# A change to a kernel

A Trainium2 kernel in raw Bass. Each change is traced through the code before it is run; then its result is given, and at the end why.

## The kernel

This version passes the check below. Parts that the changes do not touch are left out, as marked.

~~~python
from contextlib import ExitStack
import concourse.bass as bass
from concourse import mybir
F32 = mybir.dt.float32
F16 = mybir.dt.float16
I32 = mybir.dt.int32
U32 = mybir.dt.uint32
ALU = mybir.AluOpType
ACT = mybir.ActivationFunctionType
AX = mybir.AxisListType.X
EPS = 1e-5
P = 128
S_ADJ = 1024.0
S_W = 64.0
S_X = 2.0
def gnn_moe(nc, x, adj, gnn_w, gnn_b, router_w, router_b, w1, b1, wg, bg, wv, bv, w2, b2, out, rows_dram):
    N, D = x.shape
    E, _, H = w1.shape
    NT = -(-N // P)
    KD, KH = D // P, H // P
    ROW = D + E
    MAXT = (2 * N + E * P) // P
    LIN = MAXT + NT + 3
    C_W1, C_WG, C_WV, C_W2 = 0, KD * H, KD * H + KH * H, KD * H + 2 * KH * H
    C_END = C_W2 + KH * D
    HALF = C_WV
    PIECE = 1024
    assert C_END == 2 * HALF and HALF % PIECE == 0
    PIECES = C_END // PIECE
    CONV0 = 3
    SH = S_X * S_W
    SV = SH * S_W
    H_SB = 4.0 * S_X * S_W
    D_SC = S_ADJ ** -0.5
    OUT_STORES = 16 * NT
    X_PARTS = [(0, 4), (4, N // P)]
    def rows(t):
        return min(P, N - t * P)
    ctx = ExitStack()
    with ctx:
        def sb(name, shape, dt=F32):
            return ctx.enter_context(nc.sbuf_tensor(name, shape, dt))
        def sem(name):
            return ctx.enter_context(nc.semaphore(name))
        bank = [ctx.enter_context(nc.psum_tensor(f"bank{i}", [P, 512], F32)) for i in range(8)]
        ident = sb("ident", [P, P])
        before = sb("before", [P, P], F16)
        ones = sb("ones", [P, P], F16)
# ... lines 49 to 52 left out
        spare = sb("spare", [P, 1])
# ... lines 54 to 94 left out
        seen = sb("seen", [P, NT + 1, E], F16)
# ... lines 96 to 107 left out
        tiles = sb("tiles", [1, E])
        tiles_below = sb("tiles_below", [1, E, E])
        first = sb("first", [1, E])
        skip = sb("skip", [1, E - 1])
        passed = xn1[0:1].rearrange("p s d -> p (s d)")[:, 0:LIN * (E - 1)].rearrange("p (t e) -> p t e", e=E - 1)
        column = sb("column", [1, LIN])
        table = sb("table", [1, 3 * E + 1], I32)
        columns = sb("columns", [1, LIN], I32)
        grid = sb("grid", [P, E * NT])
        is_pad = sb("is_pad", [P, E * NT])
        src = sb("src", [P, E * NT], U32)
        dst = sb("dst", [P, E * NT], U32)
        dst_of = sb("dst_of", [P, LIN], U32)
        w_hi = sb("w_hi", [P, 2, C_END], F16)
        w_lo = sb("w_lo", [P, 2, C_END], F16)
        src_i = sb("src_i", [P, 1], U32)
        dst_i = sb("dst_i", [P, 1], U32)
        gates = sb("gates", [P, LIN, E])
# ... lines 126 to 128 left out
        def view(n, dt=F16):
            w = n * (2 if dt == F32 else 1)
            v = arena[:, used[0]:used[0] + w]
            used[0] += w
            return v.bitcast(F32) if dt == F32 else v
# ... lines 134 to 137 left out
        silu = view(KH * P, F32).rearrange("p (k n) -> p k n", k=KH)
        gated = view(KH * P, F32).rearrange("p (k n) -> p k n", k=KH)
        y_sb = view(D, F32)
        xg = view(ROW, F32)
        gT_hi = view(KH * P).rearrange("p (k n) -> p k n", k=KH)
        gT_lo = view(KH * P).rearrange("p (k n) -> p k n", k=KH)
        x_in = [sem(f"x_in{n}") for n in range(3)]
# ... lines 145 to 150 left out
        consts = sem("consts")
# ... lines 152 to 182 left out
        mask_ready = sem("mask_ready")
        gate_ready = sem("gate_ready")
        rank_psum = sem("rank_psum")
        at_ready = sem("at_ready")
        list_psum = sem("list_psum")
        count_psum = sem("count_psum")
        table_ready = sem("table_ready")
        src_ready = sem("src_ready")
        dst_ready = sem("dst_ready")
        w_zero = sem("w_zero")
        chain = sem("chain")
        w_hi_ready = sem("w_hi_ready")
        w_ready = sem("w_ready")
        first_copied = sem("first_copied")
        src_copied = sem("src_copied")
        dst_kept = sem("dst_kept")
        dst_copied = sem("dst_copied")
        gathered = sem("gathered")
        xg_free = sem("xg_free")
        xT_psum = sem("xT_psum")
        xhi_ready = sem("xhi_ready")
        x_ready = sem("x_ready")
# ... lines 205 to 211 left out
        gated_ready = sem("gated_ready")
# ... lines 213 to 217 left out
        def expert_columns(buf, slot):
            v = buf[:, slot]
            return (v[:, C_W1:C_WG].rearrange("p (k n) -> p k n", k=KD), v[:, C_WG:C_WV].rearrange("p (k n) -> p k n", k=KH),
                    v[:, C_WV:C_W2].rearrange("p (k n) -> p k n", k=KH), v[:, C_W2:C_END].rearrange("p (k n) -> p k n", k=KH))
        def table_at(eng, column, least, most):
            return eng.value_load(table[0:1, bass.ds(column, 1)], min_val=least, max_val=most)
        def expert_pair(eng, pair):
            first_tile = table_at(eng, 2 * pair, 0, MAXT)
            n = [table_at(eng, 2 * pair + (E + slot), 1, NT) for slot in range(2)]
            split_by = [table_at(eng, 2 * pair + (2 * E + slot), 0, MAXT + 2) for slot in range(2)]
            second_tile = nc.s_assert_within(first_tile + n[0], 1, MAXT,
                                             skip_runtime_bounds_check_because="all tiles together are MAXT at most")
            return [(0, 2 * pair, (2 * pair + (E - 1)) % E, first_tile, n[0], split_by[0]),
                    (1, 2 * pair + 1, 2 * pair, second_tile, n[1], split_by[1])]
        @block.sync
        def _(sp):
            for j in range(NT):
                r = rows(j)
                if j >= 4:
                    sp.wait_ge(adj_ready, j - 3)
                sp.dma_start(adj_stage[j % 4][0:r, :], adj[j * P:j * P + r, :]).then_inc(adj_in[j % 4], 16)
            def load_weights(e, g):
                if g == 0:
                    parts = ((w1, C_W1, C_WG), (wg, C_WG, C_WV))
                else:
                    parts = ((wv, C_WV, C_W2), (w2, C_W2, C_END))
                for src, a, b in parts:
                    v = src[bass.ds(e, 1)].rearrange("e (k p) n -> p (e k) n", p=P)
                    sp.dma_start(stage[:, a:b].rearrange("p (k n) -> p k n", k=v.shape[1]), v).then_inc(stage_in[g], 16)
            sp.wait_ge(adj_ready, NT)
            for g in range(2):
                load_weights(0, g)
            for t in range(NT):
                r = rows(t)
                sp.wait_ge(x1_ready, t + 1)
                sp.dma_start(out[t * P:t * P + r, :], x_sb[0:r, t, :]).then_inc(out_written, 16)
                sp.wait_ge(gate_ready, t + 1)
                sp.dma_start(rows_dram[t * P:t * P + r, :], row[0:r, t % 4, :]).then_inc(row_out[t % 4], 16)
            with sp.Fori(1, E) as e:
                for g in range(2):
                    sp.wait_ge(w_ready, 2 * e + (g - 1))
                    load_weights(e, g)
        @block.gpsimd
        def _(pool):
            pool.memset(ident[:], 0.0).then_inc(consts, 1)
            pool.memset(ones[:], 1.0).then_inc(consts, 1)
            pool.memset(eps[:], EPS).then_inc(consts, 1)
            pool.memset(minus_half[:], -0.5).then_inc(consts, 1)
            pool.iota(iota_p[:], [[1, P]], base=0, channel_multiplier=0, allow_small_or_imprecise_dtypes=True).then_inc(consts, 1)
            pool.iota(iota_s[:], [[1, E * NT]], base=0, channel_multiplier=0, allow_small_or_imprecise_dtypes=True).then_inc(consts, 1)
            pool.iota(iota_e[:], [[0, 2], [1, E]], base=0, channel_multiplier=0, allow_small_or_imprecise_dtypes=True).then_inc(consts, 1)
            pool.iota(token1[:], [[P, NT]], base=1, channel_multiplier=1, allow_small_or_imprecise_dtypes=True).then_inc(consts, 1)
            pool.iota(spare[:], [[1, 1]], base=N + 1, channel_multiplier=1, allow_small_or_imprecise_dtypes=True).then_inc(consts, 1)
            pool.memset(below[:], 1.0).then_inc(consts, 1)
            pool.iota(tile_no[:], [[1, LIN]], base=0, channel_multiplier=0, allow_small_or_imprecise_dtypes=True).then_inc(consts, 1)
            pool.wait_ge(consts, 11)
            pool.affine_select(out=ident[:], in_=ident[:], compare_op=ALU.not_equal, fill=1.0, base=0,
                               pattern=[[-1, P]], channel_multiplier=1).then_inc(consts, 1)
            pool.affine_select(out=before[:], in_=ones[:], compare_op=ALU.is_gt, fill=0.0, base=0,
                               pattern=[[1, P]], channel_multiplier=-1).then_inc(consts, 1)
            pool.affine_select(out=below[:], in_=below[:], compare_op=ALU.is_gt, fill=0.0, base=0,
                               pattern=[[1, E], [-1, E]], channel_multiplier=0).then_inc(consts, 1)
            pool.wait_ge(mv_ready, 1)
            pool.tensor_tensor(rstd1[:], mv[:, :, 1], eps[:], ALU.add).then_inc(eps_added, 1)
            pool.wait_ge(eps_added, 1)
            pool.tensor_tensor(rstd1[:], rstd1[:], minus_half[:], ALU.pow).then_inc(rstd1_ready, 1)
            pool.wait_ge(small_in, SMALL)
            for t in range(NT):
                r = rows(t)
                pool.wait_ge(xn1_ready, t + 1)
                pool.tensor_tensor(x_sb[0:r, t, :], x_sb[0:r, t, :], gnn_b_sb[0:r, :], ALU.add).then_inc(xb_ready, 1)
            for w in (w_hi, w_lo):
                pool.memset(w[:, 1, C_W2:C_END].bitcast(F32), 0.0).then_inc(w_zero, 1)
            pool.memset(gates[:, 0, :], 0.0).then_inc(w_zero, 1)
            pool.iota(dst_of[:, 0:1], [[1, 1]], base=N, channel_multiplier=1).then_inc(w_zero, 1)
# ... lines 293 to 307 left out
                                                 w_hi[:, 0, b:b + PIECE // 2], ALU.subtract)
                    if (a + PIECE) % HALF == 0:
                        ins.then_inc(w_ready, 1)
            def gather(c, copied, kept, tile, count):
                pool.tensor_copy(src_i[:], src[:, bass.ds(c, 1)]).then_inc(copied, 1)
                pool.tensor_copy(dst_of[:, bass.ds(tile + 1, 1)], dst[:, bass.ds(c, 1)]).then_inc(kept, 1)
                pool.wait_ge(table_ready, 1)
                pool.wait_ge(copied, count)
                pool.indirect_dma_start(out=xg, out_offset=None, in_=rows_dram,
                                        in_offset=bass.IndirectOffsetOnAxis(ap=src_i[:, 0:1], axis=0)).then_inc(gathered, 16)
            def add_rows(tile1):
                pool.wait_ge(y_ready, tile1 + 1)
                pool.wait_ge(dst_kept, tile1 + 1)
                pool.wait_ge(summed, 16 * tile1 + 16)
                pool.tensor_copy(dst_i[:], dst_of[:, bass.ds(tile1, 1)]).then_inc(dst_copied, 1)
                pool.wait_ge(table_ready, 1)
                pool.wait_ge(dst_copied, tile1 + 1)
                pool.indirect_dma_start(out=out, out_offset=bass.IndirectOffsetOnAxis(ap=dst_i[:, 0:1], axis=0),
                                        in_=y_out[:], in_offset=None, compute_op=ALU.add).then_inc(summed, 16)
            pool.wait_ge(table_ready, 2)
            total = table_at(pool, 3 * E, E, MAXT)
            c0 = pool.value_load(columns[0:1, 0:1], min_val=0, max_val=E * NT - 1)
            pool.wait_ge(src_ready, 1)
            pool.wait_ge(dst_ready, 1)
            pool.wait_ge(w_zero, 4)
            for s in range(4):
                pool.wait_ge(row_out[s], 16 * len(range(s, NT, 4)))
            gather(c0, first_copied, dst_kept, 0, 1)
            pool.wait_ge(out_written, OUT_STORES)
            with pool.Fori(0, total) as i:
                c = pool.value_load(columns[0:1, bass.ds(i + 1, 1)], min_val=0, max_val=E * NT - 1)
                pool.wait_ge(xg_free, i + 1)
                gather(c, src_copied, dst_kept, i + 1, i + 1)
                add_rows(i)
            add_rows(total)
            pool.wait_ge(summed, 16 * total + 32)
            pool.wait_ge(gathered, 16 * total + 16)
        @block.scalar
        def _(act):
            full = (N // P) * P
# ... lines 348 to 355 left out
                act.dma_start(bias_rows[n * E * KH:(n + 1) * E * KH, :], b.rearrange("e (k p) -> (e k) p", p=P)).then_inc(small_in, 16)
            act.dma_start(b2_sb[:], b2.rearrange("e d -> (e d)").partition_broadcast(P).rearrange("p (e d) -> p e d", e=E)).then_inc(small_in, 16)
            act.wait_ge(small_in, SMALL)
            act.wait_ge(consts, 14)
            act.activation(gnn_w_hi[:], gnn_w_sb[:], ACT.Copy, scale=S_W).then_inc(gnn_w_scaled, 1)
            def adj_hi(j):
                r = rows(j)
                act.wait_ge(adj_in[j % 4], 16 * (j // 4 + 1))
                act.activation(adj_split[0:r, 0, j, :], adj_stage[j % 4][0:r, :], ACT.Copy, scale=S_ADJ).then_inc(adj_hi_ready, 1)
            def h_copy(t):
                r = rows(t)
                act.wait_ge(h_psum, t + 1)
                act.activation(h_sb[0:r, t, :], bank[t % 2][0:r, 0:D], ACT.Copy, scale=H_SB / SH).then_inc(h_ready, 1)
# ... lines 369 to 384 left out
            def weights_hi(slot, g, piece):
                a = g * HALF + piece * PIECE
                return act.activation(w_hi[:, slot, a:a + PIECE], stage[:, a:a + PIECE], ACT.Copy, scale=S_W)
            def xT2_copy(t):
                r, s = rows(t), t % 2
                act.wait_ge(xT2_psum, t + 1)
                act.activation(xnT2[:, s, :, 0:r], bank[2][:, 0:KD * P].rearrange("p (k n) -> p k n", k=KD)[:, :, 0:r],
                               ACT.Copy).then_inc(xT2_ready, 1)
            def exps(t):
                r, s = rows(t), t % 2
                act.wait_ge(negm_ready, t + 1)
                act.activation(ex[0:r, s, :], sc[0:r, s, :], ACT.Exp, bias=neg_m[0:r, s:s + 1],
                               accum_out=esum[0:r, s:s + 1]).then_inc(exp_ready, 1)
# ... lines 398 to 409 left out
            def x_hi(i):
                act.wait_ge(xT_psum, i + 1)
                act.activation(xT_hi, bank[7][:, 0:KD * P].rearrange("p (k n) -> p k n", k=KD), ACT.Copy,
                               scale=S_X).then_inc(xhi_ready, 1)
            def weights_hi_group(e, slot, g):
                act.wait_ge(stage_in[g], 32 * e + 64)
                for piece in range(HALF // PIECE):
                    weights_hi(slot, g, piece).then_inc(w_hi_ready, 1)
            def scaled_y(i, e):
                act.wait_ge(table_ready, 1)
                act.wait_ge(y_sb_ready, i + 1)
                act.wait_ge(summed, 16 * i + 16)
                act.activation(y_out[:], y_sb, ACT.Copy, scale=gates[:, bass.ds(i, 1), bass.ds(e, 1)]).then_inc(y_ready, 1)
            def hidden(i, slot):
                for half in range(2):
                    act.wait_ge(hid_psum, 2 * i + (half + 1))
                    for m in (2 * half, 2 * half + 1):
                        ins = act.activation(hT_hi[:, m, :], bank[half][:, (m % 2) * P:(m % 2 + 1) * P], ACT.Identity,
                                             bias=bias_of[:, slot, 0, m:m + 1])
                    ins.then_inc(hid_hi, 1)
                x_hi(i + 1)
            def gated_units(i, slot):
                for f in range(KH + 1):
                    if f < KH:
                        act.wait_ge(gv_psum, KH * i + (f + 1))
                        act.activation(silu[:, f, :], bank[2 + f][:, 0:P], ACT.Silu, scale=1.0 / SV,
                                       bias=bias_of[:, slot, 1, f:f + 1]).then_inc(silu_ready, 1)
                    if f >= 1:
                        act.wait_ge(gated_f32, KH * i + f)
                        act.activation(gT_hi[:, f - 1, :], gated[:, f - 1, :], ACT.Copy,
                                       scale=1.0 / SV).then_inc(gated_hi, 1)
# ... lines 441 to 459 left out
                        with act.If(split_by > 0):
                            weights_hi_group(e, 1 - slot, 1)
                        act.nop()
            scaled_y(table_at(act, 3 * E, E, MAXT), E - 1)
        @block.vector
        def _(dve):
            links = [0]
            def mark(ins):
                links[0] += 1
                ins.then_inc(chain, 1)
                return links[0]
            def after(marked):
                dve.wait_ge(chain, marked)
            dve.memset(y_out[:], 0.0).then_inc(zero_ready, 1)
# ... lines 474 to 492 left out
            def xT1_lo(t):
                r = rows(t)
                dve.wait_ge(xT1_hi, t + 1)
                dve.scalar_tensor_tensor(out=xnT1[:, 1, :, t * P:t * P + r],
                                         in0=bank[2 + t % 2][:, 0:KD * P].rearrange("p (k n) -> p k n", k=KD)[:, :, 0:r],
                                         scalar=S_X, in1=xnT1[:, 0, :, t * P:t * P + r],
                                         op0=ALU.mult, op1=ALU.subtract).then_inc(xT1_ready, 1)
# ... lines 500 to 530 left out
            def weights_lo(slot, g, piece):
                a = g * HALF + piece * PIECE
                return dve.scalar_tensor_tensor(out=w_lo[:, slot, a:a + PIECE], in0=stage[:, a:a + PIECE], scalar=S_W,
                                                in1=w_hi[:, slot, a:a + PIECE], op0=ALU.mult, op1=ALU.subtract)
            def residual(t):
                r, s = rows(t), t % 2
                dve.wait_ge(agg_psum, t + 1)
                dve.wait_ge(xb_ready, t + 1)
                dve.scalar_tensor_tensor(out=x_sb[0:r, t, :], in0=bank[s][0:r, 0:D], scalar=dinv_out[0:r, t:t + 1],
                                         in1=x_sb[0:r, t, :], op0=ALU.mult, op1=ALU.add).then_inc(x1_ready, 1)
            def normalise(t):
                r, s = rows(t), t % 2
                dve.wait_ge(rstd2_ready, t + 1)
                if t >= 4:
                    dve.wait_ge(row_out[t % 4], 16 * (t // 4))
                dve.tensor_scalar(row[0:r, t % 4, 0:D], x_sb[0:r, t, :], mv2[0:r, s, 0:1], rstd2[0:r, s:s + 1],
                                  ALU.subtract, ALU.mult).then_inc(xn2_ready, 1)
            def token_tiles(n, c, p):
# ... lines 549 to 602 left out
                if p >= 0:
                    dve.tensor_scalar(at_p[0:rp, sp_, 1, :], iota_p[0:rp, :], slot_p[0:rp, 1:2], None, ALU.is_equal)
                    for k in range(2):
                        ins = dve.tensor_scalar(at_c[0:rp, sp_, k, :], iota_s[0:rp, :], slot_c[0:rp, k:k + 1],
                                                token1[0:rp, p:p + 1], ALU.is_equal, ALU.mult)
                    ins.then_inc(at_ready, 1)
                if c >= 0:
                    after(c6)
                    dve.scalar_tensor_tensor(out=row[0:rc, c % 4, D:ROW], in0=ex[0:rc, sc_, :], scalar=erec[0:rc, sc_:sc_ + 1],
                                             in1=mask[0:rc, c, :], op0=ALU.mult, op1=ALU.mult).then_inc(gate_ready, 1)
            dve.wait_ge(small_in, SMALL)
            dve.wait_ge(consts, 14)
            for t in range(NT):
                token_tiles(t, t - 2, t - 3)
                normalise(t)
            token_tiles(None, NT - 2, NT - 3)
            token_tiles(None, NT - 1, NT - 2)
            dve.wait_ge(count_psum, 1)
            a1 = mark(dve.tensor_scalar(cnt_i[:], bank[4][0:1, 0:E], float(P - 1), None, ALU.add))
            after(a1)
            a1 = mark(dve.tensor_scalar(cnt_q[:], cnt_i[:], 7, None, ALU.logical_shift_right))
            after(a1)
            a1 = mark(dve.tensor_scalar(tiles[:], cnt_q[:], 1.0, None, ALU.max))
            after(a1)
            a1 = mark(dve.tensor_tensor(tiles_below[:], below[:], tiles[:].unsqueeze(1).to_broadcast([1, E, E]), ALU.mult))
            dve.tensor_copy(table[:, E:2 * E], tiles[:])
            dve.tensor_scalar(skip[:], tiles[:, 0:E - 1], -1.0, float(NT), ALU.mult, ALU.add)
            dve.memset(table[:, 3 * E - 1:3 * E], 0)
            after(a1)
            a1 = mark(dve.tensor_reduce(first[:], tiles_below[:], AX, ALU.add))
            after(a1)
            dve.tensor_copy(table[:, 0:E], first[:])
            dve.tensor_scalar(table[:, 2 * E:3 * E - 1], first[:, 0:E - 1], 2.0, None, ALU.add)
            dve.tensor_tensor(table[:, 3 * E:3 * E + 1], first[:, E - 1:E], tiles[:, E - 1:E], ALU.add).then_inc(table_ready, 1)
            a1 = mark(dve.tensor_tensor(passed, tile_no[:].unsqueeze(2).to_broadcast([1, LIN, E - 1]),
                                        first[:, 1:E].unsqueeze(1).to_broadcast([1, LIN, E - 1]), ALU.is_ge))
            after(a1)
            a1 = mark(dve.tensor_tensor(passed, passed, skip[:].unsqueeze(1).to_broadcast([1, LIN, E - 1]), ALU.mult))
            after(a1)
            a1 = mark(dve.tensor_reduce(column[:], passed, AX, ALU.add))
            after(a1)
            a1 = mark(dve.tensor_tensor(column[:], column[:], tile_no[:], ALU.add))
            after(a1)
            dve.tensor_scalar(columns[:], column[:], float(E * NT - 1), None, ALU.min).then_inc(table_ready, 1)
            token_tiles(None, -1, NT - 1)
            dve.wait_ge(list_psum, NT)
            a1 = mark(dve.tensor_copy(grid[:], bank[5][:, 0:E * NT]))
            for f in range(KH):
                dve.memset(gT_hi[:, f, :], 0.0)
                dve.memset(gT_lo[:, f, :], 0.0).then_inc(gated_ready, 1)
            after(a1)
            dve.tensor_scalar(src[:], grid[:], -1.0, 0.0, ALU.add, ALU.max).then_inc(src_ready, 1)
            a1 = mark(dve.tensor_scalar(is_pad[:], grid[:], 0.0, spare[:, 0:1], ALU.is_equal, ALU.mult))
            after(a1)
            dve.scalar_tensor_tensor(out=dst[:], in0=grid[:], scalar=-1.0, in1=is_pad[:], op0=ALU.add, op1=ALU.add).then_inc(dst_ready, 1)
            def x_lo(i):
                dve.wait_ge(xhi_ready, i + 1)
                dve.scalar_tensor_tensor(out=xT_lo, in0=bank[7][:, 0:KD * P].rearrange("p (k n) -> p k n", k=KD), scalar=S_X,
                                         in1=xT_hi, op0=ALU.mult, op1=ALU.subtract).then_inc(x_ready, 1)
                dve.tensor_copy(gates[:, bass.ds(i + 1, 1), :], xg[:, D:ROW].unsqueeze(1)).then_inc(xg_free, 1)
            def weights_lo_group(e, slot, g):
                n = HALF // PIECE
                if g == 0:
                    after_e = nc.s_assert_within(e + 1, 1, E - 1, skip_runtime_bounds_check_because="it runs where an expert follows")
                    dve.tensor_copy(bias_of[:, slot], biases[:, :, bass.ds(after_e, 1), :].rearrange("p b e k -> p b (e k)"))
                for piece in range(n):
                    dve.wait_ge(w_hi_ready, 2 * n * e + (2 * n + g * n + piece + 1))
                    ins = weights_lo(slot, g, piece)
                ins.then_inc(w_ready, 1)
            def finish_y(i, e):
                dve.wait_ge(y_psum, i + 1)
                dve.scalar_tensor_tensor(out=y_sb, in0=bank[6][:, 0:D], scalar=1.0 / S_W,
                                         in1=b2_sb[:, bass.ds(e, 1), :].rearrange("p e d -> p (e d)"),
                                         op0=ALU.mult, op1=ALU.add).then_inc(y_sb_ready, 1)
            def hidden(i, slot, e_before):
                for half in range(2):
                    dve.wait_ge(hid_hi, 2 * i + (half + 1))
                    for m in (2 * half, 2 * half + 1):
                        ins = dve.scalar_tensor_tensor(out=hT_lo[:, m, :], in0=bank[half][:, (m % 2) * P:(m % 2 + 1) * P],
                                                       scalar=bias_of[:, slot, 0, m:m + 1], in1=hT_hi[:, m, :],
                                                       op0=ALU.add, op1=ALU.subtract)
                    ins.then_inc(hid_ready, 1)
                x_lo(i + 1)
                finish_y(i, e_before)
            def gated_units(i, slot):
                for f in range(KH + 1):
                    if f < KH:
                        dve.wait_ge(silu_ready, KH * i + (f + 1))
                        dve.scalar_tensor_tensor(out=gated[:, f, :], in0=bank[2 + f][:, P:2 * P], scalar=bias_of[:, slot, 2, f:f + 1],
                                                 in1=silu[:, f, :], op0=ALU.add, op1=ALU.mult).then_inc(gated_f32, 1)
                    if f >= 1:
                        dve.wait_ge(gated_hi, KH * i + f)
                        dve.scalar_tensor_tensor(out=gT_lo[:, f - 1, :], in0=gated[:, f - 1, :], scalar=1.0 / SV,
                                                 in1=gT_hi[:, f - 1, :], op0=ALU.mult, op1=ALU.subtract).then_inc(gated_ready, 1)
            dve.wait_ge(gathered, 16)
            x_lo(0)
            with dve.Fori(0, E // 2) as pair:
                for slot, e, e_before, t0, n, split_by in expert_pair(dve, pair):
# ... lines 701 to 712 left out
                        with dve.If(split_by > 0):
                            weights_lo_group(e, 1 - slot, 1)
                        dve.nop()
            finish_y(table_at(dve, 3 * E, E, MAXT), E - 1)
        @block.tensor
        def _(pe):
            def three(o, a_hi, a_lo, b_hi, b_lo, start, stop):
                pe.matmul(o, a_hi, b_hi, start=start, stop=False, skip_group_check=True)
                pe.matmul(o, a_hi, b_lo, start=False, stop=False, skip_group_check=True)
                return pe.matmul(o, a_lo, b_hi, start=False, stop=stop, skip_group_check=True)
            pe.wait_ge(consts, 14)
            pe.wait_ge(small_in, SMALL)
            nb = 3 * E * KH
            pe.transpose(bank[7][:, 0:nb], bias_rows[:, :], ident[0:nb, 0:nb]).then_inc(bias_T, 1)
            def xT1(t):
                r = rows(t)
                pe.wait_ge(xn1_ready, t + 1)
                if t >= 2:
                    pe.wait_ge(xT1_ready, t - 1)
                for k in range(KD):
                    ins = pe.transpose(bank[2 + t % 2][:, k * P:k * P + r], xn1[0:r, t % 2, k * P:(k + 1) * P], ident[0:r, 0:r])
                ins.then_inc(xT1_psum, 1)
            def h_rows(t):
                r = rows(t)
                pe.wait_ge(xT1_ready, t + 1)
                if t == 0:
                    pe.wait_ge(dve_consts, 1)
                if t >= 2:
                    pe.wait_ge(h_ready, t - 1)
                for k in range(KD):
                    ins = three(bank[t % 2][0:r, 0:D], xnT1[:, 0, k, t * P:t * P + r], xnT1[:, 1, k, t * P:t * P + r],
                                gnn_w_hi[:, k, :], gnn_w_lo[:, k, :], k == 0, k == KD - 1)
                ins.then_inc(h_psum, 1)
            def degrees(j):
                rj = rows(j)
                pe.wait_ge(adj_ready, j + 1)
                for t in range(NT):
                    r = rows(t)
                    for part in range(2):
                        ins = pe.matmul(bank[6][0:r, t:t + 1], adj_split[0:rj, part, j, t * P:t * P + r], ones[0:rj, 0:1],
                                        start=(j == 0 and t == 0 and part == 0), stop=(j == NT - 1 and part == 1), skip_group_check=True)
                return ins
# ... lines 755 to 774 left out
            def xT2(t):
                r, s = rows(t), t % 2
                pe.wait_ge(xn2_ready, t + 1)
                if t >= 1:
                    pe.wait_ge(xT2_ready, t)
                for k in range(KD):
                    ins = pe.transpose(bank[2][:, k * P:k * P + r], row[0:r, t % 4, k * P:(k + 1) * P], ident[0:r, 0:r])
                ins.then_inc(xT2_psum, 1)
            def score(t):
                r, s = rows(t), t % 2
                pe.wait_ge(xT2_ready, t + 1)
                if t >= 1:
                    pe.wait_ge(negm_ready, t)
                for k in range(KD):
                    ins = pe.matmul(bank[3][0:r, 0:E], xnT2[:, s, k, 0:r], router_w_sb[:, k, :], start=(k == 0), stop=(k == KD - 1))
                ins.then_inc(score_psum, 1)
            def ranks(t):
                r = rows(t)
                pe.wait_ge(mask_ready, t + 1)
                if 1 <= t < NT - 1:
                    pe.wait_ge(at_ready, t)
                pe.matmul(bank[4][0:r, 0:E], before[0:r, 0:r], mask[0:r, t, :], start=True, stop=False)
                pe.matmul(bank[4][0:r, 0:E], ones[:, 0:r], seen[:, t, :], start=False, stop=True).then_inc(rank_psum, 1)
            def listing(t):
                r, s = rows(t), t % 2
                pe.wait_ge(at_ready, t + 1)
                for k in range(2):
                    ins = pe.matmul(bank[5][:, 0:E * NT], at_p[0:r, s, k, :], at_c[0:r, s, k, :],
                                    start=(t == 0 and k == 0), stop=(t == NT - 1 and k == 1), skip_group_check=True)
                ins.then_inc(list_psum, 1)
            for t in range(NT + 2):
                if t < NT:
# ... lines 807 to 819 left out
            score(NT - 1)
            ranks(NT - 2)
            listing(NT - 3)
            pe.wait_ge(mask_ready, NT)
            pe.wait_ge(at_ready, NT - 1)
            pe.matmul(bank[4][:, 0:E], ones[:, :], seen[:, NT, :], start=True, stop=True).then_inc(count_psum, 1)
            pe.wait_ge(table_ready, 1)
            ranks(NT - 1)
            listing(NT - 2)
            listing(NT - 1)
            def xT(i):
                pe.wait_ge(gathered, 16 * i + 16)
                for k in range(KD):
                    ins = pe.transpose(bank[7][:, k * P:(k + 1) * P], xg[:, k * P:(k + 1) * P], ident[:, :])
                ins.then_inc(xT_psum, 1)
            pe.wait_ge(bias_ready, 1)
            pe.wait_ge(w_zero, 4)
            xT(0)
            def output_layer(i, slot):
                w2_h, w2_l = expert_columns(w_hi, slot)[3], expert_columns(w_lo, slot)[3]
                for f in range(KH):
                    pe.wait_ge(gated_ready, KH * i + (f + 1))
                    ins = three(bank[6][:, 0:D], gT_hi[:, f, :], gT_lo[:, f, :], w2_h[:, f, :], w2_l[:, f, :],
                                f == 0, f == KH - 1)
                ins.then_inc(y_psum, 1)
            def expert_tile(i, e, slot, slot_before):
                w1_h, wg_h, wv_h, _ = expert_columns(w_hi, slot)
                w1_l, wg_l, wv_l, _ = expert_columns(w_lo, slot)
                pe.wait_ge(w_ready, 2 * e + 2)
                pe.wait_ge(x_ready, i + 1)
                for half in range(2):
                    for m in (2 * half, 2 * half + 1):
                        for k in range(KD):
                            c = slice(m * P, (m + 1) * P)
                            ins = three(bank[half][:, (m % 2) * P:(m % 2 + 1) * P], w1_h[:, k, c], w1_l[:, k, c],
                                        xT_hi[:, k, :], xT_lo[:, k, :], m % 2 == 0 and k == 0, k == KD - 1)
                    ins.then_inc(hid_psum, 1)
                xT(i + 1)
                output_layer(i, slot_before)
                def gate_value(f, k):
                    c = slice(f * P, (f + 1) * P)
                    three(bank[2 + f][:, 0:P], wg_h[:, k, c], wg_l[:, k, c], hT_hi[:, k, :], hT_lo[:, k, :], k == 0, k == KH - 1)
                    return three(bank[2 + f][:, P:2 * P], wv_h[:, k, c], wv_l[:, k, c], hT_hi[:, k, :], hT_lo[:, k, :],
                                 False, k == KH - 1)
                pe.wait_ge(hid_ready, 2 * i + 1)
                for k in range(2):
                    for f in range(KH):
                        gate_value(f, k)
                pe.wait_ge(hid_ready, 2 * i + 2)
                for f in range(KH):
                    for k in range(2, KH):
                        ins = gate_value(f, k)
                    ins.then_inc(gv_psum, 1)
# ... lines 873 to 876 left out
                        with pe.Fori(t0 + 1, t0 + n) as i:
                            expert_tile(i, e, slot, slot)
                        pe.nop()
            output_layer(table_at(pe, 3 * E, E, MAXT), (E - 1) % 2)
SMALL = 16 * 8
_INS = ["x", "adj", "L0_gnn_weight", "L0_gnn_bias", "L0_ffn_router_w", "L0_ffn_router_b", "L0_ffn_w1", "L0_ffn_b1",
        "L0_ffn_wg", "L0_ffn_bg", "L0_ffn_wv", "L0_ffn_bv", "L0_ffn_w2", "L0_ffn_b2"]
def kernel(**inputs):
# ... lines 885 to 890 left out
    for name in _INS:
        a = _np.ascontiguousarray(inputs[name])
        arrays[f"in_{name}"] = a
        args.append(nc.dram_tensor(f"in_{name}", a.shape, _mybir.dt.from_np(a.dtype), kind="ExternalInput").ap())
    n, d = inputs["x"].shape
    e = inputs["L0_ffn_b1"].shape[0]
    args.append(nc.dram_tensor("out", (n + P, d), _mybir.dt.float32, kind="ExternalOutput").ap())
    args.append(nc.dram_tensor("rows", (n, d + e), _mybir.dt.float32, kind="Internal").ap())
# ... lines 899 to 902 left out
~~~

## The check

Each version is built for the chip and then run in the instruction-level simulator with its race detector on. The run must end, and the outputs must be finite and agree with the reference within bounds. A version can fail by a data race, a semaphore race, a deadlock, NaN or inf, wrong values, a read of memory that it has not written, or a refusal by the build. The simulator fills memory that was never written with NaN and refuses most reads of bytes that still belong to an earlier tile.

## Change 1, to the kernel above

~~~diff
--- before.py
+++ after.py
@@ -111,7 +111,9 @@
         skip = sb("skip", [1, E - 1])
         passed = xn1[0:1].rearrange("p s d -> p (s d)")[:, 0:LIN * (E - 1)].rearrange("p (t e) -> p t e", e=E - 1)
         column = sb("column", [1, LIN])
-        table = sb("table", [1, 3 * E + 1], I32)
+        follows = sb("follows", [1, E // 2])
+        parts = sb("parts", [1, E // 2])
+        table = sb("table", [1, E // 2 + 1], I32)
         columns = sb("columns", [1, LIN], I32)
         grid = sb("grid", [P, E * NT])
         is_pad = sb("is_pad", [P, E * NT])
@@ -138,6 +140,7 @@
         silu = view(KH * P, F32).rearrange("p (k n) -> p k n", k=KH)
         gated = view(KH * P, F32).rearrange("p (k n) -> p k n", k=KH)
         y_sb = view(D, F32)
+        landing = view(ROW, F32)
         xg = view(ROW, F32)
         gT_hi = view(KH * P).rearrange("p (k n) -> p k n", k=KH)
         gT_lo = view(KH * P).rearrange("p (k n) -> p k n", k=KH)
@@ -198,7 +201,7 @@
         dst_kept = sem("dst_kept")
         dst_copied = sem("dst_copied")
         gathered = sem("gathered")
-        xg_free = sem("xg_free")
+        xg_ready = sem("xg_ready")
         xT_psum = sem("xT_psum")
         xhi_ready = sem("xhi_ready")
         x_ready = sem("x_ready")
@@ -219,16 +222,18 @@
             v = buf[:, slot]
             return (v[:, C_W1:C_WG].rearrange("p (k n) -> p k n", k=KD), v[:, C_WG:C_WV].rearrange("p (k n) -> p k n", k=KH),
                     v[:, C_WV:C_W2].rearrange("p (k n) -> p k n", k=KH), v[:, C_W2:C_END].rearrange("p (k n) -> p k n", k=KH))
-        def table_at(eng, column, least, most):
-            return eng.value_load(table[0:1, bass.ds(column, 1)], min_val=least, max_val=most)
+        def tiles_in_all(eng):
+            return eng.value_load(table[0:1, E // 2:E // 2 + 1], min_val=E, max_val=MAXT)
         def expert_pair(eng, pair):
-            first_tile = table_at(eng, 2 * pair, 0, MAXT)
-            n = [table_at(eng, 2 * pair + (E + slot), 1, NT) for slot in range(2)]
-            split_by = [table_at(eng, 2 * pair + (2 * E + slot), 0, MAXT + 2) for slot in range(2)]
-            second_tile = nc.s_assert_within(first_tile + n[0], 1, MAXT,
-                                             skip_runtime_bounds_check_because="all tiles together are MAXT at most")
-            return [(0, 2 * pair, (2 * pair + (E - 1)) % E, first_tile, n[0], split_by[0]),
-                    (1, 2 * pair + 1, 2 * pair, second_tile, n[1], split_by[1])]
+            word = eng.value_load(table[0:1, bass.ds(pair, 1)], min_val=0, max_val=(1 << 15) - 1)
+            def field(value, least, most):
+                return nc.s_assert_within(value, least, most, skip_runtime_bounds_check_because="the word was packed from such values")
+            t0 = field(word & 63, 0, MAXT)
+            n0 = field((word >> 6) & 15, 1, NT)
+            n1 = field((word >> 10) & 15, 1, NT)
+            t1 = nc.s_assert_within(t0 + n0, 1, MAXT, skip_runtime_bounds_check_because="all tiles together are MAXT at most")
+            return [(0, 2 * pair, (2 * pair + (E - 1)) % E, t0, n0, t0 + 2),
+                    (1, 2 * pair + 1, 2 * pair, t1, n1, (t1 + 2) * (word >> 14))]
         @block.sync
         def _(sp):
             for j in range(NT):
@@ -269,14 +274,16 @@
             pool.iota(token1[:], [[P, NT]], base=1, channel_multiplier=1, allow_small_or_imprecise_dtypes=True).then_inc(consts, 1)
             pool.iota(spare[:], [[1, 1]], base=N + 1, channel_multiplier=1, allow_small_or_imprecise_dtypes=True).then_inc(consts, 1)
             pool.memset(below[:], 1.0).then_inc(consts, 1)
+            pool.memset(follows[:], float(1 << 14)).then_inc(consts, 1)
             pool.iota(tile_no[:], [[1, LIN]], base=0, channel_multiplier=0, allow_small_or_imprecise_dtypes=True).then_inc(consts, 1)
-            pool.wait_ge(consts, 11)
+            pool.wait_ge(consts, 12)
             pool.affine_select(out=ident[:], in_=ident[:], compare_op=ALU.not_equal, fill=1.0, base=0,
                                pattern=[[-1, P]], channel_multiplier=1).then_inc(consts, 1)
             pool.affine_select(out=before[:], in_=ones[:], compare_op=ALU.is_gt, fill=0.0, base=0,
                                pattern=[[1, P]], channel_multiplier=-1).then_inc(consts, 1)
             pool.affine_select(out=below[:], in_=below[:], compare_op=ALU.is_gt, fill=0.0, base=0,
                                pattern=[[1, E], [-1, E]], channel_multiplier=0).then_inc(consts, 1)
+            pool.memset(follows[:, E // 2 - 1:E // 2], 0.0).then_inc(consts, 1)
             pool.wait_ge(mv_ready, 1)
             pool.tensor_tensor(rstd1[:], mv[:, :, 1], eps[:], ALU.add).then_inc(eps_added, 1)
             pool.wait_ge(eps_added, 1)
@@ -308,40 +315,53 @@
                                                  w_hi[:, 0, b:b + PIECE // 2], ALU.subtract)
                     if (a + PIECE) % HALF == 0:
                         ins.then_inc(w_ready, 1)
-            def gather(c, copied, kept, tile, count):
+            def gather(to):
+                pool.indirect_dma_start(out=to, out_offset=None, in_=rows_dram,
+                                        in_offset=bass.IndirectOffsetOnAxis(ap=src_i[:, 0:1], axis=0)).then_inc(gathered, 16)
+            def gather_column(c, copied, tile, count):
                 pool.tensor_copy(src_i[:], src[:, bass.ds(c, 1)]).then_inc(copied, 1)
-                pool.tensor_copy(dst_of[:, bass.ds(tile + 1, 1)], dst[:, bass.ds(c, 1)]).then_inc(kept, 1)
+                pool.tensor_copy(dst_of[:, bass.ds(tile + 1, 1)], dst[:, bass.ds(c, 1)]).then_inc(dst_kept, 1)
                 pool.wait_ge(table_ready, 1)
                 pool.wait_ge(copied, count)
-                pool.indirect_dma_start(out=xg, out_offset=None, in_=rows_dram,
-                                        in_offset=bass.IndirectOffsetOnAxis(ap=src_i[:, 0:1], axis=0)).then_inc(gathered, 16)
+                gather(landing)
             def add_rows(tile1):
                 pool.wait_ge(y_ready, tile1 + 1)
-                pool.wait_ge(dst_kept, tile1 + 1)
                 pool.wait_ge(summed, 16 * tile1 + 16)
                 pool.tensor_copy(dst_i[:], dst_of[:, bass.ds(tile1, 1)]).then_inc(dst_copied, 1)
                 pool.wait_ge(table_ready, 1)
                 pool.wait_ge(dst_copied, tile1 + 1)
                 pool.indirect_dma_start(out=out, out_offset=bass.IndirectOffsetOnAxis(ap=dst_i[:, 0:1], axis=0),
                                         in_=y_out[:], in_offset=None, compute_op=ALU.add).then_inc(summed, 16)
-            pool.wait_ge(table_ready, 2)
-            total = table_at(pool, 3 * E, E, MAXT)
-            c0 = pool.value_load(columns[0:1, 0:1], min_val=0, max_val=E * NT - 1)
-            pool.wait_ge(src_ready, 1)
-            pool.wait_ge(dst_ready, 1)
-            pool.wait_ge(w_zero, 4)
             for s in range(4):
                 pool.wait_ge(row_out[s], 16 * len(range(s, NT, 4)))
-            gather(c0, first_copied, dst_kept, 0, 1)
+            pool.wait_ge(src_ready, 1)
+            gather(xg)
+            pool.wait_ge(dst_ready, 1)
+            pool.tensor_copy(dst_of[:, 1:2], dst[:, 0:1]).then_inc(dst_kept, 1)
+            pool.wait_ge(table_ready, 2)
+            total = tiles_in_all(pool)
+            c1 = pool.value_load(columns[0:1, 1:2], min_val=0, max_val=E * NT - 1)
+            pool.wait_ge(gathered, 16)
+            pool.tensor_copy(gates[:, 1, :], xg[:, D:ROW])
+            gather_column(c1, first_copied, 1, 1)
+            pool.wait_ge(w_zero, 4)
             pool.wait_ge(out_written, OUT_STORES)
             with pool.Fori(0, total) as i:
-                c = pool.value_load(columns[0:1, bass.ds(i + 1, 1)], min_val=0, max_val=E * NT - 1)
-                pool.wait_ge(xg_free, i + 1)
-                gather(c, src_copied, dst_kept, i + 1, i + 1)
+                left, kept = i + 1, i + 2
+                pool.wait_ge(dst_kept, left)
+                pool.wait_ge(gathered, 16 * i + 32)
+                c = pool.value_load(columns[0:1, bass.ds(kept, 1)], min_val=0, max_val=E * NT - 1)
+                pool.wait_ge(table_ready, 1)
+                pool.wait_ge(xT_psum, left)
+                pool.tensor_copy(xg[:, 0:D], landing[:, 0:D])
+                pool.tensor_copy(gates[:, bass.ds(kept, 1), :], landing[:, D:ROW].unsqueeze(1)).then_inc(xg_ready, 1)
+                pool.wait_ge(xg_ready, left)
+                gather_column(c, src_copied, kept, left)
                 add_rows(i)
+            pool.wait_ge(dst_kept, total + 1)
             add_rows(total)
             pool.wait_ge(summed, 16 * total + 32)
-            pool.wait_ge(gathered, 16 * total + 16)
+            pool.wait_ge(gathered, 16 * total + 32)
         @block.scalar
         def _(act):
             full = (N // P) * P
@@ -356,7 +376,7 @@
                 act.dma_start(bias_rows[n * E * KH:(n + 1) * E * KH, :], b.rearrange("e (k p) -> (e k) p", p=P)).then_inc(small_in, 16)
             act.dma_start(b2_sb[:], b2.rearrange("e d -> (e d)").partition_broadcast(P).rearrange("p (e d) -> p e d", e=E)).then_inc(small_in, 16)
             act.wait_ge(small_in, SMALL)
-            act.wait_ge(consts, 14)
+            act.wait_ge(consts, 16)
             act.activation(gnn_w_hi[:], gnn_w_sb[:], ACT.Copy, scale=S_W).then_inc(gnn_w_scaled, 1)
             def adj_hi(j):
                 r = rows(j)
@@ -460,7 +480,7 @@
                         with act.If(split_by > 0):
                             weights_hi_group(e, 1 - slot, 1)
                         act.nop()
-            scaled_y(table_at(act, 3 * E, E, MAXT), E - 1)
+            scaled_y(tiles_in_all(act), E - 1)
         @block.vector
         def _(dve):
             links = [0]
@@ -611,31 +631,41 @@
                     dve.scalar_tensor_tensor(out=row[0:rc, c % 4, D:ROW], in0=ex[0:rc, sc_, :], scalar=erec[0:rc, sc_:sc_ + 1],
                                              in1=mask[0:rc, c, :], op0=ALU.mult, op1=ALU.mult).then_inc(gate_ready, 1)
             dve.wait_ge(small_in, SMALL)
-            dve.wait_ge(consts, 14)
+            dve.wait_ge(consts, 16)
             for t in range(NT):
                 token_tiles(t, t - 2, t - 3)
                 normalise(t)
             token_tiles(None, NT - 2, NT - 3)
             token_tiles(None, NT - 1, NT - 2)
+            token_tiles(None, -1, NT - 1)
+            for f in range(KH):
+                dve.memset(gT_hi[:, f, :], 0.0)
+                dve.memset(gT_lo[:, f, :], 0.0).then_inc(gated_ready, 1)
+            dve.wait_ge(list_psum, NT)
+            a1 = mark(dve.tensor_scalar(src[:], bank[5][:, 0:E * NT], -1.0, 0.0, ALU.add, ALU.max))
+            after(a1)
+            dve.tensor_copy(src_i[:], src[:, 0:1]).then_inc(src_ready, 1)
             dve.wait_ge(count_psum, 1)
             a1 = mark(dve.tensor_scalar(cnt_i[:], bank[4][0:1, 0:E], float(P - 1), None, ALU.add))
+            dve.tensor_copy(grid[:], bank[5][:, 0:E * NT])
             after(a1)
             a1 = mark(dve.tensor_scalar(cnt_q[:], cnt_i[:], 7, None, ALU.logical_shift_right))
             after(a1)
             a1 = mark(dve.tensor_scalar(tiles[:], cnt_q[:], 1.0, None, ALU.max))
+            mark(dve.tensor_scalar(is_pad[:], grid[:], 0.0, spare[:, 0:1], ALU.is_equal, ALU.mult))
             after(a1)
+            mark(dve.scalar_tensor_tensor(out=parts[:], in0=tiles[:, 0::2], scalar=64.0, in1=follows[:], op0=ALU.mult, op1=ALU.add))
             a1 = mark(dve.tensor_tensor(tiles_below[:], below[:], tiles[:].unsqueeze(1).to_broadcast([1, E, E]), ALU.mult))
-            dve.tensor_copy(table[:, E:2 * E], tiles[:])
-            dve.tensor_scalar(skip[:], tiles[:, 0:E - 1], -1.0, float(NT), ALU.mult, ALU.add)
-            dve.memset(table[:, 3 * E - 1:3 * E], 0)
             after(a1)
             a1 = mark(dve.tensor_reduce(first[:], tiles_below[:], AX, ALU.add))
-            after(a1)
-            dve.tensor_copy(table[:, 0:E], first[:])
-            dve.tensor_scalar(table[:, 2 * E:3 * E - 1], first[:, 0:E - 1], 2.0, None, ALU.add)
-            dve.tensor_tensor(table[:, 3 * E:3 * E + 1], first[:, E - 1:E], tiles[:, E - 1:E], ALU.add).then_inc(table_ready, 1)
+            a2 = mark(dve.scalar_tensor_tensor(out=parts[:], in0=tiles[:, 1::2], scalar=1024.0, in1=parts[:], op0=ALU.mult, op1=ALU.add))
+            after(a2)
+            dve.tensor_tensor(table[:, 0:E // 2], parts[:], first[:, 0::2], ALU.add)
+            dve.tensor_tensor(table[:, E // 2:E // 2 + 1], first[:, E - 1:E], tiles[:, E - 1:E], ALU.add).then_inc(table_ready, 1)
+            dve.tensor_scalar(skip[:], tiles[:, 0:E - 1], -1.0, float(NT), ALU.mult, ALU.add)
             a1 = mark(dve.tensor_tensor(passed, tile_no[:].unsqueeze(2).to_broadcast([1, LIN, E - 1]),
                                         first[:, 1:E].unsqueeze(1).to_broadcast([1, LIN, E - 1]), ALU.is_ge))
+            dve.scalar_tensor_tensor(out=dst[:], in0=grid[:], scalar=-1.0, in1=is_pad[:], op0=ALU.add, op1=ALU.add).then_inc(dst_ready, 1)
             after(a1)
             a1 = mark(dve.tensor_tensor(passed, passed, skip[:].unsqueeze(1).to_broadcast([1, LIN, E - 1]), ALU.mult))
             after(a1)
@@ -644,22 +674,10 @@
             a1 = mark(dve.tensor_tensor(column[:], column[:], tile_no[:], ALU.add))
             after(a1)
             dve.tensor_scalar(columns[:], column[:], float(E * NT - 1), None, ALU.min).then_inc(table_ready, 1)
-            token_tiles(None, -1, NT - 1)
-            dve.wait_ge(list_psum, NT)
-            a1 = mark(dve.tensor_copy(grid[:], bank[5][:, 0:E * NT]))
-            for f in range(KH):
-                dve.memset(gT_hi[:, f, :], 0.0)
-                dve.memset(gT_lo[:, f, :], 0.0).then_inc(gated_ready, 1)
-            after(a1)
-            dve.tensor_scalar(src[:], grid[:], -1.0, 0.0, ALU.add, ALU.max).then_inc(src_ready, 1)
-            a1 = mark(dve.tensor_scalar(is_pad[:], grid[:], 0.0, spare[:, 0:1], ALU.is_equal, ALU.mult))
-            after(a1)
-            dve.scalar_tensor_tensor(out=dst[:], in0=grid[:], scalar=-1.0, in1=is_pad[:], op0=ALU.add, op1=ALU.add).then_inc(dst_ready, 1)
             def x_lo(i):
                 dve.wait_ge(xhi_ready, i + 1)
                 dve.scalar_tensor_tensor(out=xT_lo, in0=bank[7][:, 0:KD * P].rearrange("p (k n) -> p k n", k=KD), scalar=S_X,
                                          in1=xT_hi, op0=ALU.mult, op1=ALU.subtract).then_inc(x_ready, 1)
-                dve.tensor_copy(gates[:, bass.ds(i + 1, 1), :], xg[:, D:ROW].unsqueeze(1)).then_inc(xg_free, 1)
             def weights_lo_group(e, slot, g):
                 n = HALF // PIECE
                 if g == 0:
@@ -694,7 +712,6 @@
                         dve.wait_ge(gated_hi, KH * i + f)
                         dve.scalar_tensor_tensor(out=gT_lo[:, f - 1, :], in0=gated[:, f - 1, :], scalar=1.0 / SV,
                                                  in1=gT_hi[:, f - 1, :], op0=ALU.mult, op1=ALU.subtract).then_inc(gated_ready, 1)
-            dve.wait_ge(gathered, 16)
             x_lo(0)
             with dve.Fori(0, E // 2) as pair:
                 for slot, e, e_before, t0, n, split_by in expert_pair(dve, pair):
@@ -713,14 +730,14 @@
                         with dve.If(split_by > 0):
                             weights_lo_group(e, 1 - slot, 1)
                         dve.nop()
-            finish_y(table_at(dve, 3 * E, E, MAXT), E - 1)
+            finish_y(tiles_in_all(dve), E - 1)
         @block.tensor
         def _(pe):
             def three(o, a_hi, a_lo, b_hi, b_lo, start, stop):
                 pe.matmul(o, a_hi, b_hi, start=start, stop=False, skip_group_check=True)
                 pe.matmul(o, a_hi, b_lo, start=False, stop=False, skip_group_check=True)
                 return pe.matmul(o, a_lo, b_hi, start=False, stop=stop, skip_group_check=True)
-            pe.wait_ge(consts, 14)
+            pe.wait_ge(consts, 16)
             pe.wait_ge(small_in, SMALL)
             nb = 3 * E * KH
             pe.transpose(bank[7][:, 0:nb], bias_rows[:, :], ident[0:nb, 0:nb]).then_inc(bias_T, 1)
@@ -791,7 +808,7 @@
             def ranks(t):
                 r = rows(t)
                 pe.wait_ge(mask_ready, t + 1)
-                if 1 <= t < NT - 1:
+                if t >= 1:
                     pe.wait_ge(at_ready, t)
                 pe.matmul(bank[4][0:r, 0:E], before[0:r, 0:r], mask[0:r, t, :], start=True, stop=False)
                 pe.matmul(bank[4][0:r, 0:E], ones[:, 0:r], seen[:, t, :], start=False, stop=True).then_inc(rank_psum, 1)
@@ -820,21 +837,19 @@
             score(NT - 1)
             ranks(NT - 2)
             listing(NT - 3)
-            pe.wait_ge(mask_ready, NT)
-            pe.wait_ge(at_ready, NT - 1)
-            pe.matmul(bank[4][:, 0:E], ones[:, :], seen[:, NT, :], start=True, stop=True).then_inc(count_psum, 1)
-            pe.wait_ge(table_ready, 1)
             ranks(NT - 1)
             listing(NT - 2)
             listing(NT - 1)
-            def xT(i):
-                pe.wait_ge(gathered, 16 * i + 16)
+            pe.matmul(bank[4][:, 0:E], ones[:, :], seen[:, NT, :], start=True, stop=True).then_inc(count_psum, 1)
+            def xT(i, rows_there):
+                pe.wait_ge(*rows_there)
                 for k in range(KD):
                     ins = pe.transpose(bank[7][:, k * P:(k + 1) * P], xg[:, k * P:(k + 1) * P], ident[:, :])
                 ins.then_inc(xT_psum, 1)
             pe.wait_ge(bias_ready, 1)
             pe.wait_ge(w_zero, 4)
-            xT(0)
+            xT(0, (gathered, 16))
+            pe.wait_ge(table_ready, 1)
             def output_layer(i, slot):
                 w2_h, w2_l = expert_columns(w_hi, slot)[3], expert_columns(w_lo, slot)[3]
                 for f in range(KH):
@@ -854,7 +869,7 @@
                             ins = three(bank[half][:, (m % 2) * P:(m % 2 + 1) * P], w1_h[:, k, c], w1_l[:, k, c],
                                         xT_hi[:, k, :], xT_lo[:, k, :], m % 2 == 0 and k == 0, k == KD - 1)
                     ins.then_inc(hid_psum, 1)
-                xT(i + 1)
+                xT(i + 1, (xg_ready, i + 1))
                 output_layer(i, slot_before)
                 def gate_value(f, k):
                     c = slice(f * P, (f + 1) * P)
@@ -877,7 +892,7 @@
                         with pe.Fori(t0 + 1, t0 + n) as i:
                             expert_tile(i, e, slot, slot)
                         pe.nop()
-            output_layer(table_at(pe, 3 * E, E, MAXT), (E - 1) % 2)
+            output_layer(tiles_in_all(pe), (E - 1) % 2)
 SMALL = 16 * 8
 _INS = ["x", "adj", "L0_gnn_weight", "L0_gnn_bias", "L0_ffn_router_w", "L0_ffn_router_b", "L0_ffn_w1", "L0_ffn_b1",
         "L0_ffn_wg", "L0_ffn_bg", "L0_ffn_wv", "L0_ffn_bv", "L0_ffn_w2", "L0_ffn_b2"]
~~~

### Trace

1. The diff, hunk by hunk.
- `table` shrinks to E//2+1 words; `follows` and `parts` are new [1, E//2] F32 tiles.
- `landing`, a ROW-wide F32 view of the arena, goes before `xg`, so `xg`, `gT_hi` and `gT_lo` shift.
- `xg_free` becomes `xg_ready`.
- `expert_pair` unpacks one word per pair; `tiles_in_all` reads the last word.
- Pool adds two memsets of `follows`; the `consts` waits become 12 and 16.
- Pool gathers tile 0 into `xg`, later tiles into `landing`, copies to `xg` and `gates`, and moves its waits.
- DVE moves the last token tile, the gT memsets, `src`, `grid`, `is_pad` and `dst`, packs the words and writes `src_i`.
- `x_lo` loses its gates copy, and DVE loses `wait_ge(gathered, 16)`.
- PE moves the count matmul after the listings, `ranks` waits `at_ready` for every t >= 1, and `xT` takes its wait as an argument.

2. Constants. Increments before the first pool wait: ident, ones, eps, minus_half, iota_p, iota_s, iota_e, token1, spare, below, follows, tile_no = 12. Three selects and the second memset give 16. The second memset of `follows` comes after `wait_ge(consts, 12)`, so it is ordered after the first. DVE reads `follows` after `wait_ge(consts, 16)`.

3. Packing. `parts` = 64·tiles_even + follows, then + 1024·tiles_odd, then + first_even. Are the fields disjoint? They need MAXT <= 63 and NT <= 15. `transpose(bank[7][:, 0:nb])` needs 3·E·KH <= 128, and `hidden` uses m = 0..3, so KH = 4, H = 512 and E is at most 10. `adj_split` costs about 512·NT² bytes per partition beside w_hi, w_lo and a weight stage; at NT = 16 it alone takes 128 KiB, with x_sb and the weights on top, which passes the roughly 208 KiB that the Trainium skill on SBUF size leaves. So NT fits four bits, and MAXT, about 2·NT + E, stays below 64. The word is under 2^15, exact in fp32. Unpacked: `word & 63`, `(word >> 6) & 15`, `(word >> 10) & 15`, `word >> 14`. Bit 14 is 0 only for the last pair, so the last expert's split is 0 as before, and the others are first + 2.

4. DVE chain. Is `grid` complete when `is_pad` reads it? `grid` is issued before `cnt_q`, and `after(a1)` on `cnt_q` stands between. The DVE queue is strict FIFO, so the later marked completion covers it. `parts` is rewritten only after `after(a1)` on `tiles_below`, which follows its first write. `after(a2)` covers `first`, whose reduce is one place earlier. `dst` reads `is_pad` after `after(a2)`. `table` and `skip` are covered by the wait on the marked `passed` before the next use of `skip`, and DVE's own table loads come later still. Each chain wait names a count reached only in that order.

5. PE against DVE at the end of routing. `token_tiles(None, NT-1, NT-2)` supplies mask NT and at NT-1. PE then does `ranks(NT-1)`, and DVE's `token_tiles(None, -1, NT-1)` uses that rank and raises `at_ready` to NT. The body of token_tiles is partly left out; the printed marks show this order. `listing(NT-1)` waits at NT, then the count matmul overwrites bank 4, whose last rank was consumed before at NT. `mask_ready` NT, which the old count awaited for `seen[:, NT]`, is awaited by `ranks(NT-1)`. DVE now waits `list_psum` before `count_psum`, PE's order of issue. No cycle.

6. PSUM. DVE reads bank 5 for `src` and `grid` and bank 4 for `cnt_i`. Can `gate_value`, writing banks 2 to 5, overtake? It waits `hid_ready`, raised in DVE's tile loop after all of these. The count matmul is in bank 4 while DVE reads bank 5: different banks. `xT(0)` writes bank 7 after `bias_ready`.

7. First gather. DVE writes `src`, waits on the chain, copies `src_i` and raises `src_ready`. Pool waits the four `row_out` semaphores and `src_ready`, then gathers into `xg`. Column 0 is right for tile 0: `first[:, 1:E]` is at least 1, so `column[0]` = 0. Pool overwrites `src_i` only after `gathered` 16.

8. Pool loop, i = 0. The `xg` gather gives 16 and `gather_column(c1)` gives 32; the loop waits 32. `xT_psum` 1 frees `xg`. The copy to `xg` precedes the gates copy that raises `xg_ready` to 1, and each core works its partitions in order, so completion of the second covers the first. `xg_ready` 1 also says that `landing` has been read before it is gathered into again. i = 5: gathered 112 comes from seven gathers, kept = 7. Last, i = total-1: kept = total+1, at most MAXT+1, and dst_of index total+2, at most MAXT+2; both lie inside LIN = MAXT+NT+3. Gathers number total+2, matching `16 * total + 32`.

9. `dst_kept`. Increment k writes `dst_of[k]` for k = 1 and index k+1 after `gather_column`'s tile argument: is that off by one? `gather_column(c1, first_copied, 1, 1)` writes `dst_of[2]` as increment 2, and iteration i writes index i+3 as increment i+3. `add_rows(i)` needs increment i and has waited i+1. The tail waits total+1. Sound.

10. Gates. `gates[:, 1]` has no semaphore of its own. `scaled_y(1)` waits `summed` 32, raised by `add_rows(0)`, after later pool completions. For middle i, `gates[:, i]` was written in iteration i-2; `scaled_y(i)` waits `y_sb_ready`, which follows PE's `xg_ready` wait. `gates[:, 0]` is covered by PE's `w_zero` 4.

11. Tile loop cycle? PE at tile i waits `xg_ready` i+1, which pool raises before `add_rows(i)`; that waits `y_ready` i+1 from PE's `output_layer(i)`, after `xT(i+1)`. Pool's i+1 needs only that. No cycle. Bank 7 is rewritten after `x_ready` i+1.

12. Table reads. `xT(0)` no longer implies `table_ready`. PE regains it with `pe.wait_ge(table_ready, 1)`, pool waits 2 and DVE owns the writes. Act's waits before its `expert_pair` are in left out lines; `scaled_y` prints one, but act might have leaned on `x_hi(0)`. This remains open and is not a finding.

13. Arena. The new view is ROW fp32 words and its backing tile is left out. Its old users should be behind `row_out` for the gathers and behind `agg_psum` for the gT memsets. Register `&`, `>>` and the product of two values rest on the builder; expressions are lowered to register operations.

14. Weighing. No fault is certain in the printed lines. The riskiest new access is the pool copy into `xg[:, 0:D]`, closed by `pool.wait_ge(xT_psum, left)` before it and `xg_ready` after it. The remaining doubt is act's load of `table` and the register product. The forecast is a pass.

Verdict before the run: it passes the check (chance of passing: 73 in 100).

### Result

The version passed the check.

## Why change 1 passed

A near version failed with a data race:

~~~text
RaceCondition: Single-core race (core 0)
READ(parts) without proper synchronization with prior op WRITE(parts) which is DVE instruction #338, but this READ is only synchronized with DVE instructions through #337.
Prior Instruction I-1594 : DVE TensorScalarPtr out=[dt.float32@parts_set:[[4, 1], [1, 4]]] in=[dt.float32@tiles_set:[[8, 1], [2, 4]], 64, dt.float32@follows_set:[[4, 1], [1, 4]]] op0=AluOpType.mult reverse0=False op1=AluOpType.add reverse1=False apply_transpose=False is_tensor_scalar_addr=False is_scalar_tensor_tensor=True is_tensor_tensor_scan=False negate_second_output=False  update:S[chain]++1
[cut]
~~~

From that version to this one:

~~~diff
--- before.py
+++ after.py
@@ -327,5 +327,4 @@
             def add_rows(tile1):
                 pool.wait_ge(y_ready, tile1 + 1)
-                pool.wait_ge(dst_kept, tile1 + 1)
                 pool.wait_ge(summed, 16 * tile1 + 16)
                 pool.tensor_copy(dst_i[:], dst_of[:, bass.ds(tile1, 1)]).then_inc(dst_copied, 1)
@@ -350,4 +349,5 @@
             with pool.Fori(0, total) as i:
                 left, kept = i + 1, i + 2
+                pool.wait_ge(dst_kept, left)
                 pool.wait_ge(gathered, 16 * i + 32)
                 c = pool.value_load(columns[0:1, bass.ds(kept, 1)], min_val=0, max_val=E * NT - 1)
@@ -359,4 +359,5 @@
                 gather_column(c, src_copied, kept, left)
                 add_rows(i)
+            pool.wait_ge(dst_kept, total + 1)
             add_rows(total)
             pool.wait_ge(summed, 16 * total + 32)
@@ -652,8 +653,8 @@
             after(a1)
             a1 = mark(dve.tensor_scalar(tiles[:], cnt_q[:], 1.0, None, ALU.max))
-            b1_ = mark(dve.tensor_scalar(is_pad[:], grid[:], 0.0, spare[:, 0:1], ALU.is_equal, ALU.mult))
+            mark(dve.tensor_scalar(is_pad[:], grid[:], 0.0, spare[:, 0:1], ALU.is_equal, ALU.mult))
             after(a1)
+            mark(dve.scalar_tensor_tensor(out=parts[:], in0=tiles[:, 0::2], scalar=64.0, in1=follows[:], op0=ALU.mult, op1=ALU.add))
             a1 = mark(dve.tensor_tensor(tiles_below[:], below[:], tiles[:].unsqueeze(1).to_broadcast([1, E, E]), ALU.mult))
-            a2 = mark(dve.scalar_tensor_tensor(out=parts[:], in0=tiles[:, 0::2], scalar=64.0, in1=follows[:], op0=ALU.mult, op1=ALU.add))
             after(a1)
             a1 = mark(dve.tensor_reduce(first[:], tiles_below[:], AX, ALU.add))
@@ -849,4 +850,5 @@
             pe.wait_ge(w_zero, 4)
             xT(0, (gathered, 16))
+            pe.wait_ge(table_ready, 1)
             def output_layer(i, slot):
                 w2_h, w2_l = expert_columns(w_hi, slot)[3], expert_columns(w_lo, slot)[3]
~~~

The weak point is `parts`, written with factor 64.0 and then read and rewritten by the DVE with factor 1024.0. Here the first write is marked before `tiles_below`. The `after(a1)` following `tiles_below` waits for the later mark, so it also covers the earlier one before the 1024.0 instruction is issued.

In the near version the two were swapped: `tiles_below` took mark `a1`, and `parts` took the next mark as `a2`. The code then waited only `after(a1)`. `a2` was overwritten by the second `parts` instruction without having been waited on. The message names that write: I-1594, with scalar 64 and `follows_set`, is DVE #338, while the read is synchronized only through #337, which is likely `tiles_below`. The unguarded reader is likely the 1024.0 instruction.

The rule comes from the message: queue order on the DVE does not order a read after a write; with no explicit drain between them, a waited semaphore count must cover the write. The Trainium skill's VectorE page agrees that the automatic DRAIN after each DVE op is no fence, but it measured that one intervening DVE op removes the stale read. The near version had the `first` reduce between them, so harm on a chip is unclear and not run.

The trace in hindsight. The forecast was right. Step 4 decided it: "`parts` is rewritten only after `after(a1)` on `tiles_below`, which follows its first write" is exactly the order the near version lacked. Step 14 ranked the pool copy into `xg` above this place, though the near run failed at `parts`.

Step 9 is false at "index k+1": increment k writes `dst_of[k]`; increment 2 writes index 2, and iteration i makes increment i+3 at index i+3. The step's conclusion stands.

Step 3 rested on an unprinted shape for `adj_split`; the message now shows four pairs, so E is 8. Steps 5, 12 and 13 touched left-out lines. The pass settles, for the simulator, act's table load, the arena's size and the register product.

To carry over. When marked instructions on one engine are reordered or a mark variable is reused, check that each reader's last waited count is at least the mark of every write it reads, not merely that another instruction stands between.
